# A change to a kernel

A Trainium2 kernel in raw Bass. Each change is traced through the code before it is run; then its result is given, and at the end why.

## The inputs

From the reference program:

~~~python
kernel_name = 'mk_conv_preact_d2_conv_nchw256_r4_9e6244'
_drawn_inputs = setup_inputs
def setup_inputs(seed: int=0):
    np.random.seed(seed)
    _w = jnp.asarray
    def _rec_inputs():
        import jax
        import jax.numpy as jnp
        _gk = jax.random.key(seed)
        x = -0.000125 + 0.9999 * jax.random.normal(jax.random.fold_in(_gk, 1), (2, 64, 64, 64), jnp.float32)
        return x
    x = _rec_inputs()
    def _L0_conv_setup():
        import jax, jax.numpy as jnp
        import numpy as np
        B, N, D = (2, 64, 64)
        key = jax.random.key(seed)
        ks = jax.random.split(key, 9)
        s = 1.0 / np.sqrt(D)
        return {'pair_repr': jax.random.normal(ks[0], (B, N, N, D), dtype=jnp.float32), 'Wa': jax.random.uniform(ks[1], (D, D), jnp.float32, -s, s), 'ba': jax.random.uniform(ks[2], (D,), jnp.float32, -s, s), 'Wb': jax.random.uniform(ks[3], (D, D), jnp.float32, -s, s), 'bb': jax.random.uniform(ks[4], (D,), jnp.float32, -s, s), 'Wg': jax.random.uniform(ks[5], (D, D), jnp.float32, -s, s), 'bg': jax.random.uniform(ks[6], (D,), jnp.float32, -s, s), 'Wo': jax.random.uniform(ks[7], (D, D), jnp.float32, -s, s), 'bo': jax.random.uniform(ks[8], (D,), jnp.float32, -s, s)}
    _L0_conv_all = _L0_conv_setup()
    _L0_conv_in = {k: v for k, v in _L0_conv_all.items() if k in ('Wa', 'ba', 'Wb', 'bb', 'Wg', 'bg', 'Wo', 'bo')}
    del _L0_conv_all
    def _L1_conv_setup():
        import jax, jax.numpy as jnp
        import numpy as np
        from jax import lax
        B, C, H, W = (8, 64, 32, 32)
        KS = 4
        key = jax.random.key(seed)
        x = jax.random.normal(key, (B, C, H, W), dtype=jnp.float32)
        k1 = jnp.array([1.0, 3.0, 3.0, 1.0], dtype=jnp.float32)
        k2 = jnp.outer(k1, k1)
        k2 = k2 / k2.sum() * 4.0
        filt = jnp.broadcast_to(k2[None, None, :, :], (C, 1, KS, KS)).astype(jnp.float32)
        return {'x': x, 'filt': filt}
    _L1_conv_all = _L1_conv_setup()
    _L1_conv_in = {k: v for k, v in _L1_conv_all.items() if k in ('filt',)}
    del _L1_conv_all
    return {'x': x, 'L0_conv_Wa': _L0_conv_in['Wa'], 'L0_conv_ba': _L0_conv_in['ba'], 'L0_conv_Wb': _L0_conv_in['Wb'], 'L0_conv_bb': _L0_conv_in['bb'], 'L0_conv_Wg': _L0_conv_in['Wg'], 'L0_conv_bg': _L0_conv_in['bg'], 'L0_conv_Wo': _L0_conv_in['Wo'], 'L0_conv_bo': _L0_conv_in['bo'], 'L1_conv_filt': _L1_conv_in['filt']}
def setup_inputs(seed=0):
    import zlib
    import numpy as np
    out = dict(_drawn_inputs(seed))
    spreads = {}
    factors = {}
    for name, (base, spread) in spreads.items():
        noise = np.random.default_rng([zlib.crc32(name.encode()), seed]).standard_normal(out[name].shape)
        drawn = base * np.exp(spread * noise) if base else spread * noise
        out[name] = jnp.asarray(drawn.astype(out[name].dtype))
    for name, factor in factors.items():
        out[name] = (out[name] * factor).astype(out[name].dtype)
    return out
~~~

## The kernel

This version passes the check below. Lines that stand in the diff are not repeated here, as marked.

~~~python
import numpy as np
import concourse.bass as bass
from concourse import mybir
from contextlib import ExitStack
WAVES = 4
ROWS = 8
CH = 4
TAPS = 16
def place():
    p = np.arange(128)
    return p // 8, p % 8
def mask_columns():
    p = np.arange(128)
# ... lines 14 to 21 stand in the diff
    wg, wb, wo = (np.concatenate([m] * 2, axis=0) for m in (Wg, Wb, Wo))
    cols = np.tile(np.stack([ba[order], bg], axis=1), (2, 1))
    rows = np.tile(np.concatenate([bb, bo])[None, :], (128, 1))
    channel = 16 * np.arange(WAVES)[None, :] + place()[0][:, None]
    taps = filt.reshape(64, TAPS)[channel].reshape(128, WAVES * TAPS)
    return [wa, wg, wb, wo, cols, rows, taps]
def preact_pair_mix_blur(nc, x, params, out):
    fp32 = mybir.dt.float32
    ALU = mybir.AluOpType
    ACT = mybir.ActivationFunctionType
    B, C, H, D = x.shape
    UNITS = 2 * WAVES
    LAST = WAVES - 1
    EPS = 1e-5
    def slab_view(image, w, b):
        return image[b, 16 * w:16 * w + 16, :, :].rearrange("c (q r) d -> (c q) (r d)", r=ROWS)
    ctx = ExitStack()
    with ctx:
        def sb(name, shape):
            return ctx.enter_context(nc.sbuf_tensor(name, shape, fp32))
        def pb(name, shape):
            return ctx.enter_context(nc.psum_tensor(name, shape, fp32))
# ... lines 44 to 51 stand in the diff
        bo = brow[:, D:2 * D].rearrange("p (n d) -> p n d", n=1)
        ftap = ftap.rearrange("p (w a b) -> p w a b", w=WAVES, a=4)
        xs = sb("xs", [128, WAVES, 2, ROWS, D])
        gn = sb("gn", [128, WAVES, ROWS, 2, D])
        xb = sb("xb", [128, WAVES, 2, ROWS, D])
        rt = sb("rt", [128, WAVES, ROWS * 128])
        at = sb("at", [128, 2, 2, CH, D])
        bsb = sb("bsb", [128, 2, 2, CH, D])
# ... lines 60 to 66 stand in the diff
        mv = sb("mv", [128, 2, WAVES, 2, 2])
        minus = sb("minus", [128, 2, 2, WAVES, 2])
        nmu = minus[:, :, 0, :, :]
        dev = sb("dev", [128, 2, WAVES, 2])
# ... lines 71 to 77 stand in the diff
        taps = terms[:, :, 0, 0:4]
        tsum = sb("tsum", [128, WAVES])
        diag = sb("diag", [128, 4, 128])
        half = sb("half", [128, 4])
        warm = sb("warm", [128, 1])
        zeros = sb("zeros", [128, 128])
# ... lines 84 to 98 stand in the diff
        b_done, bsb_ready = sem("b_done"), sem("bsb_ready")
# ... lines 100 to 106 stand in the diff
        right_ready = sem("right_ready")
        add_done, y_dve = sem("add_done"), sem("y_dve")
        last_base, last_sum, last_shift = sem("last_base"), sem("last_sum"), sem("last_shift")
        block = ctx.enter_context(nc.Block())
        XJOBS = [range(0, 1), range(1, 2), range(2, 4)]
        X1JOB = len(XJOBS)
        def nth(job, step):
            return 2 * job + step + 1
        def job_of(tile, job):
            k, ws = (0, XJOBS[job]) if job < X1JOB else (1, range(job - X1JOB, job - X1JOB + 1))
            cols = tile[:, k, ws.start:ws.stop]
            return cols.rearrange("p w b -> p (w b)") if len(cols.shape) == 3 else cols.rearrange("p w b s -> p (w b) s")
        def both_of(job):
            k, ws = (0, XJOBS[job]) if job < X1JOB else (1, range(job - X1JOB, job - X1JOB + 1))
            return minus[:, k, :, ws.start:ws.stop, :].rearrange("p s w b -> p s (w b)")
        def columns(job):
            return 2 * len(XJOBS[job]) if job < X1JOB else 2
        def unit_of(wave, n):
            return wave.rearrange("p (r t n x) -> p n t r x", r=ROWS, t=2, n=2)[:, n]
        def by_row(half):
            return half.rearrange("p t (r x) -> p t r x", r=ROWS)
        def rows_of(wave, n):
            return wave.rearrange("p (i r q) -> p i r q", r=ROWS, q=8)[:, :, 4 * n:4 * n + 4, :]
        def by_image(bank):
            return bank.rearrange("p (r i q) -> p i r q", r=4, q=8)
        @block.sync
        def _(sp):
            def load(w, b):
                sp.dma_start(xs[:, w, b, :, :].rearrange("p r d -> p (r d)"),
                             slab_view(x, w, b)).then_inc(xs_in[w][b], 16)
            load(0, 0)
            load(0, 1)
            sp.dma_start(par[:, 0:MASKS], params[:, 0:MASKS]).then_inc(masks_in, 16)
            sp.dma_start(par[:, MASKS:], params[:, MASKS:]).then_inc(params_in, 16)
            for w in range(1, WAVES):
                for b in range(2):
                    load(w, b)
            def store(w, b):
                sp.dma_start(slab_view(out, w, b),
                             y[:, w, b, :, :].rearrange("p r d -> p (r d)")).then_inc(stored, 16)
            for w in range(LAST):
# ... lines 148 to 155 stand in the diff
        def _(pool):
            own_steps = [0]
            def link(ins):
                own_steps[0] += 1
                ins.then_inc(pool_step, 1)
                pool.wait_ge(pool_step, own_steps[0])
            def inverse_root(job):
                pool.wait_ge(veps_ready, job + 1)
                nc.gpsimd.tensor_tensor(job_of(rstd, job), job_of(veps, job), half[:, 0:columns(job)],
                                        ALU.pow).then_inc(rstd_done, 1)
# ... lines 166 to 171 stand in the diff
                if w < LAST:
                    link(last)
                    last = nc.gpsimd.tensor_scalar(coef[:, w, :, 0], coef[:, w, :, 0], 1.0, 1.0, ALU.add, ALU.mult)
                last.then_inc(coef_ready, 1)
            def filter_base(w):
                pool.wait_ge(coef_ready, w + 1)
                nc.gpsimd.tensor_scalar(y[:, w, 0, :, :], x1[:, w, 0, 0:ROWS, 0:D], coef[:, w, 0, 0:1], beta[:, w, 0:1],
                                        ALU.mult, ALU.add).then_inc(base0_ready, 1)
            def normalise(w):
                for b in range(2):
                    last = nc.gpsimd.tensor_scalar(gn[:, w, :, b, :], xs[:, w, b, :, :], nmu[:, 0, w, b:b + 1],
                                                   rstd[:, 0, w, b:b + 1], ALU.add, ALU.mult)
                last.then_inc(gn_ready, 1)
            def add_bo(w):
                for b in range(2):
                    pool.wait_ge(xs_in[w][b], 16)
                    nc.gpsimd.tensor_tensor(xb[:, w, b, :, :], xs[:, w, b, :, :],
                                            bo.broadcast_to([128, ROWS, D]), ALU.add).then_inc(xb_ready, 1)
            def add_product(w, b, k):
                n = 2 * w + b
                pool.wait_ge(prod_ready, 2 * n + k + 1)
                return nc.gpsimd.tensor_tensor(y[:, w, b, :, :], y[:, w, b, :, :], prod[:, n % 2, k, :, :], ALU.add)
            def add_products(w, b):
                pool.wait_ge(right_ready, 2 * w + b + 1)
                link(add_product(w, b, 0))
                add_product(w, b, 1).then_inc(add_done, 1)
            nc.gpsimd.memset(half[:], -0.5).then_inc(half_set, 1)
            pool.wait_ge(half_set, 1)
            inverse_root(0)
            pool.wait_ge(params_in, 16)
            pool.wait_ge(gn0_ready, 2)
            add_bo(0)
            inverse_root(1)
            pool.wait_ge(rstd_done, 2)
            normalise(1)
            add_bo(1)
            pool.wait_ge(taps_ready, 1)
            for k in range(4):
                last = nc.gpsimd.tensor_scalar(diag[:, k, :], ident, taps[:, LAST, k:k + 1], 0.0, ALU.mult, ALU.add)
            last.then_inc(diag_ready, 1)
            add_bo(2)
            inverse_root(2)
# ... lines 214 to 222 stand in the diff
            filter_base(1)
            add_products(1, 0)
            add_products(1, 1)
            filter_coefs(2)
            filter_base(2)
            add_products(2, 0)
            pool.wait_ge(right_ready, 6)
            link(add_product(2, 1, 0))
            filter_coefs(LAST)
            add_product(2, 1, 1).then_inc(add_done, 1)
        @block.scalar
        def _(act):
            act.wait_ge(half_set, 1)
            nc.scalar.activation(warm[:], half[:, 0:1], ACT.Sigmoid)
            def transposed_out(w, n):
                act.wait_ge(t_done, 2 * w + n + 1)
                nc.scalar.activation(rows_of(rt[:, w, :], n), by_image(ps_ot[:, n, :]), ACT.Copy).then_inc(rt_ready, 1)
            def a_out(g):
                act.wait_ge(a_done, g + 1)
                if g >= 2:
                    act.wait_ge(ab_done, g - 1)
                nc.scalar.activation(at[:, g % 2, :, :, :].rearrange("p b c j -> p b (c j)"), ps_ag[:, :, 0:256],
                                     ACT.Identity, bias=bcol[:, 0:1]).then_inc(at_ready, 1)
            def gate_out(g):
                act.wait_ge(g_done, g + 1)
                if g >= 2:
# ... lines 249 to 265 stand in the diff
                act.wait_ge(halo_ready, w + 1)
                if n >= 2:
                    act.wait_ge(add_done, n - 1)
                nc.scalar.activation(prod[:, n % 2, k, :, :], x1[:, w, b, 1:ROWS + 1, k:D + k], ACT.Copy,
                                     scale=coef[:, w, b, k + 2:k + 3]).then_inc(prod_ready, 1)
            transposed_out(0, 0)
            act.wait_ge(params_in, 16)
            for g in range(UNITS):
                w, n = divmod(g, 2)
# ... lines 275 to 280 stand in the diff
                    if w >= 2:
                        filter_base1(w - 2)
                else:
                    if w >= 2:
                        filter_product(w - 2, 1, 0)
                    if w + 1 < WAVES:
                        transposed_out(w + 1, 0)
                        transposed_out(w + 1, 1)
# ... lines 289 to 313 stand in the diff
            def link(ins):
                steps[0] += 1
                ins.then_inc(dve_step, 1)
                dve.wait_ge(dve_step, steps[0])
            def x_part(w, b):
                dve.wait_ge(xs_in[w][b], 16)
                return nc.vector.bn_stats(part[:, 0, w, b, :], xs[:, w, b, :, :].rearrange("p r d -> p (r d)"))
            def x1_part(w):
                dve.wait_ge(x1_ready, 2 * w + 2)
                for b in range(2):
                    last = nc.vector.bn_stats(part[:, 1, w, b, :], x1[:, w, b, 0:ROWS, 0:D])
                link(last)
            def aggregate(job):
                for n in range(columns(job)):
                    last = nc.vector.bn_aggr(job_of(mv, job)[:, n, :], job_of(part, job)[:, n, :])
# ... lines 329 to 352 stand in the diff
                if g >= 2:
                    dve.wait_ge(ab_done, g - 1)
                nc.vector.tensor_tensor(
                    bsb[:, g % 2, :, :, :],
                    ps_ab[:, :, 256:512].rearrange("p b (c l) -> p b c l", l=D),
                    bb.broadcast_to([128, 2, CH, D]), ALU.add).then_inc(bsb_ready, 1)
            def z_out(g):
                w, n = divmod(g, 2)
                dve.wait_ge(gate_ready, g + 1)
                dve.wait_ge(ab_done, g + 1)
                nc.vector.tensor_tensor(unit_of(zt[:, w, :], n), by_row(ps_ab[:, :, 0:256]), by_row(gate[:, g % 2, :, :]),
                                        ALU.mult).then_inc(zt_ready, 1)
            def x1_out(w, b):
                if b == 0:
                    dve.wait_ge(o_done, w + 1)
                dve.wait_ge(xb_ready, 2 * w + b + 1)
                nc.vector.tensor_tensor(x1[:, w, b, 0:ROWS, 0:D], ps_ot[:, b, :].rearrange("p (r d) -> p r d", d=D),
                                        xb[:, w, b, :, :], ALU.add).then_inc(x1_ready, 1)
# ... lines 371 to 379 stand in the diff
                link(nc.vector.scalar_tensor_tensor(yw, x1[:, LAST, 0, row:ROWS + row, col:D + col],
                                                    taps[:, LAST, k:k + 1], yw, ALU.mult, ALU.add))
            nc.vector.memset(zeros[:], 0.0).then_inc(zeros_set, 1)
            for b in range(2):
                last = x_part(0, b)
            link(last)
            aggregate(0)
            deviation(0)
            variance(0)
            dve.wait_ge(rstd_done, 1)
            dve.wait_ge(minus_ready, 1)
            for n in range(2):
                for b in range(2):
                    last = nc.vector.tensor_scalar(gn[:, 0, 4 * n:4 * n + 4, b, :], xs[:, 0, b, 4 * n:4 * n + 4, :],
                                                   nmu[:, 0, 0, b:b + 1], rstd[:, 0, 0, b:b + 1], ALU.add, ALU.mult)
                last.then_inc(gn0_ready, 1)
            x_part(1, 0)
            dve.wait_ge(t_done, 2)
            nc.vector.tensor_copy(rows_of(rt[:, 0, :], 1), by_image(ps_ot[:, 1, :])).then_inc(rt0_dve, 1)
            link(x_part(1, 1))
            aggregate(1)
            x_part(2, 0)
            deviation(1)
            dve.wait_ge(params_in, 16)
            for b in range(2):
                nc.vector.tensor_copy(terms[:, :, b, 0:4].rearrange("p w (a b) -> p w a b", b=2), ftap[:, :, 1:4:2, 1:4:2])
            nc.vector.tensor_reduce(tsum[:], ftap[:, :, 1:4:2, 1:4:2], mybir.AxisListType.XY, ALU.add).then_inc(taps_ready, 1)
            dve.wait_ge(taps_ready, 1)
            for g in range(UNITS):
                w, n = divmod(g, 2)
                if g == 0:
                    variance(1)
                    b_out(0)
                    x_part(2, 1)
                    x_part(3, 0)
                    z_out(0)
                elif g == 1:
                    link(x_part(3, 1))
                    b_out(1)
# ... lines 419 to 474 stand in the diff
                n = columns(job)
                pe.wait_ge(to_stat, nth(job, step))
# ... lines 477 to 490 stand in the diff
                    pe.wait_ge(gn0_ready, n + 1)
                else:
                    pe.wait_ge(gn_ready, w)
                    if w >= 2:
                        pe.wait_ge(x1_ready, 2 * w - 2)
                for r in range(4):
                    last = nc.tensor.matmul(
                        ps_ot[:, n, 128 * r:128 * r + 128].rearrange("p (x t q) -> p t x q", t=2, q=8),
                        gn[:, w, 4 * n + r, :, :].rearrange("p b d -> p (b d)"),
                        ident.rearrange("p (t x q) -> p t x q", t=2, q=8), start=True, stop=True, is_transpose=True)
                last.then_inc(t_done, 1)
            def unit_images(g, b, t):
                w, n = divmod(g, 2)
                return rt[64 * b:64 * b + 64, w, 512 * n:512 * n + 512].rearrange(
                    "p (c t r q) -> p t c r q", c=CH, t=2, q=8)[:, t]
            def product_a(g):
                w = g // 2
                if g == 0:
                    pe.wait_ge(rt0_dve, 1)
                pe.wait_ge(rt_ready, 2 * w + 1)
                if g >= 1:
                    pe.wait_ge(gate_ready, g)
                for b in range(2):
                    for t in range(2):
                        last = nc.tensor.matmul(
                            ps_ag[64 * t:64 * t + 64, b, 0:256].rearrange("p (c j) -> p c j", c=CH),
                            W_A[64 * b:64 * b + 64, :],
                            unit_images(g, b, t).rearrange("p c r q -> p c (r q)"), start=True, stop=True)
                last.then_inc(a_done, 1)
            def product_b(g):
                if g >= 1:
                    pe.wait_ge(zt_ready, g)
                for c in range(CH):
                    for b in range(2):
                        for t in range(2):
                            last = nc.tensor.matmul(
                                ps_ab[64 * t:64 * t + 64, b, 256 + 64 * c:320 + 64 * c],
                                unit_images(g, b, t)[:, c].rearrange("p r q -> p (r q)"), W_B[64 * b:64 * b + 64, :],
                                start=True, stop=True)
                last.then_inc(b_done, 1)
            def product_g(g):
                pe.wait_ge(at_ready, g + 1)
                for b in range(2):
                    for t in range(2):
                        m = 64 * (b ^ t)
                        last = nc.tensor.matmul(
                            ps_ag[m:m + 64, t, 256:512].rearrange("p (r c q) -> p c r q", r=ROWS, q=8),
                            W_G[64 * b:64 * b + 64, :], unit_images(g, b, t), start=True, stop=True)
                last.then_inc(g_done, 1)
            def product_ab(g):
                pe.wait_ge(at_ready, g + 1)
                pe.wait_ge(bsb_ready, g + 1)
                for c in range(CH):
                    for b in range(2):
                        for t in range(2):
                            m, k = 64 * (b ^ t), slice(64 * t, 64 * t + 64)
                            last = nc.tensor.matmul(
                                ps_ab[m:m + 64, t, 0:256].rearrange("p (r c q) -> p c r q", r=ROWS, q=8)[:, c],
                                bsb[k, g % 2, b, c, :],
                                at[k, g % 2, b, c, :].rearrange("p (r q) -> p r q", q=8), start=True, stop=True)
                last.then_inc(ab_done, 1)
            def product_o(w):
                pe.wait_ge(zt_ready, 2 * w + 2)
                if w == LAST:
                    pe.wait_ge(x1_ready, 2 * LAST)
                else:
                    pe.wait_ge(rt_ready, 2 * w + 3)
                for r in range(ROWS):
                    for h in range(2):
                        for t in range(2):
                            last = nc.tensor.matmul(
                                ps_ot[64 * t:64 * t + 64, h ^ t, 64 * r:64 * r + 64],
                                zt[64 * h:64 * h + 64, w, 128 * r + 64 * t:128 * r + 64 * t + 64],
                                W_O[64 * h:64 * h + 64, :], start=True, stop=True)
# ... lines 565 to 574 stand in the diff
                    ps_ag[:, 0, :].rearrange("p (r d) -> p r d", d=D)[:, rows, cols], diag[:, k, :],
                    x1[:, LAST, 1, rows.start + row:rows.stop + row, cols.start + col:cols.stop + col],
                    start=(k == 0), stop=(k == 2 and rows.stop - rows.start == 1))
            pe.wait_ge(zeros_set, 1)
            idle_products(10)
            pe.wait_ge(masks_in, 16)
            stat_product(0, 0)
            idle_products(2)
            stat_product(0, 1)
            idle_products(7)
            transposes(0, 0)
            transposes(0, 1)
            idle_products(4)
            pe.wait_ge(params_in, 16)
            for g in range(UNITS):
                w, n = divmod(g, 2)
                product_a(g)
                if g == 0:
                    stat_product(1, 0)
                    product_b(g)
                    stat_product(1, 1)
# ... lines 596 to 632 stand in the diff
            pe.wait_ge(pad_ready, WAVES)
            last_product(1, slice(0, ROWS), slice(D - 1, D))
            pe.wait_ge(halo_ready, WAVES)
            last_product(3, *every)
            last_product(2, slice(ROWS - 1, ROWS), slice(0, D)).then_inc(last_sum, 1)
def kernel(x, L0_conv_Wa, L0_conv_ba, L0_conv_Wb, L0_conv_bb, L0_conv_Wg, L0_conv_bg, L0_conv_Wo, L0_conv_bo,
           L1_conv_filt):
    import concourse.bacc as _bacc
    from concourse.bass_utils import run_bass_kernel_spmd as _run
    given = [np.asarray(a) for a in (L0_conv_Wa, L0_conv_ba, L0_conv_Wb, L0_conv_bb, L0_conv_Wg, L0_conv_bg,
                                     L0_conv_Wo, L0_conv_bo, L1_conv_filt)]
    arrays = {
        "x": np.ascontiguousarray(x),
        "params": np.ascontiguousarray(np.concatenate(mask_columns() + parameter_columns(*given), axis=1)),
    }
    nc = _bacc.Bacc("TRN2", target_bir_lowering=False, num_devices=1)
    args = [nc.dram_tensor(n, a.shape, mybir.dt.from_np(a.dtype), kind="ExternalInput").ap()
            for n, a in arrays.items()]
    out = nc.dram_tensor("out", arrays["x"].shape, mybir.dt.float32, kind="ExternalOutput").ap()
    preact_pair_mix_blur(nc, *args, out)
    return _run(nc, [arrays], core_ids=[0]).results[0]["out"]
~~~

## The check

Each version is built for the chip and then run in the instruction-level simulator with its race detector on. The run must end, and the outputs must be finite and agree with the reference within bounds. A version can fail by a data race, a semaphore race, a deadlock, NaN or inf, wrong values, a read of memory that it has not written, or a refusal by the build. The simulator fills memory that was never written with NaN and refuses most reads of bytes that still belong to an earlier tile.

## Change 1, to the kernel above

~~~diff
--- before.py
+++ after.py
@@ -14,8 +14,8 @@
     c, q = place()
     average = (c[:, None] // 2 == c[None, :] // 2) / 16.0
     above = (p[:, None] == p[None, :] + 1) & (q[None, :] != 7)
-    last = (q == 7)[:, None]
-    return [m.astype(np.float32) for m in (average, np.eye(128), above, last)]
+    bottom = average * (q == 7)[None, :]
+    return [m.astype(np.float32) for m in (average, np.eye(128), above, bottom)]
 def parameter_columns(Wa, ba, Wb, bb, Wg, bg, Wo, bo, filt):
     order = (8 * np.arange(8)[None, :] + np.arange(8)[:, None]).reshape(64)
     wa = np.concatenate([Wa[:, order]] * 2, axis=0)
@@ -44,8 +44,8 @@
         def sem(name):
             return ctx.enter_context(nc.semaphore(name))
         par = sb("par", [128, params.shape[1]])
-        ends = np.cumsum([0, 128, 128, 128, 1, 64, 64, 64, 64, 2, 2 * D, WAVES * TAPS]).tolist()
-        average, ident, above, last_row, W_A, W_G, W_B, W_O, bcol, brow, ftap = (
+        ends = np.cumsum([0, 128, 128, 128, 128, 64, 64, 64, 64, 2, 2 * D, WAVES * TAPS]).tolist()
+        average, ident, above, bottom, W_A, W_G, W_B, W_O, bcol, brow, ftap = (
             par[:, a:b] for a, b in zip(ends, ends[1:]))
         MASKS = ends[2]
         bb = brow[:, 0:D].rearrange("p (b n d) -> p b n d", b=1, n=1)
@@ -60,7 +60,7 @@
         gate = sb("gate", [128, 2, 2, 256])
         zt = sb("zt", [128, WAVES, ROWS * 128])
         x1 = sb("x1", [128, WAVES, 2, ROWS + 1, D + 1])
-        x1b = sb("x1b", [128, 2, ROWS, D])
+        x1b = sb("x1b", [128, ROWS, D])
         y = sb("y", [128, WAVES, 2, ROWS, D])
         prod = sb("prod", [128, 2, 2, ROWS, D])
         part = sb("part", [128, 2, WAVES, 2, 6])
@@ -71,7 +71,6 @@
         square = sb("square", [128, 2, WAVES, 2])
         veps = sb("veps", [128, 2, WAVES, 2])
         rstd = sb("rstd", [128, 2, WAVES, 2])
-        mu_last = sb("mu_last", [128, WAVES, 2])
         coef = sb("coef", [128, WAVES, 2, 5])
         terms = sb("terms", [128, WAVES, 2, 5])
         beta = coef[:, :, :, 4]
@@ -84,15 +83,18 @@
         ps_ag = pb("ps_ag", [128, 2, 512])
         ps_ab = pb("ps_ab", [128, 2, 512])
         ps_ot = pb("ps_ot", [128, 2, 512])
-        ps_h = pb("ps_h", [128, 512])
+        ps_f = pb("ps_f", [128, 512])
         ps_s = pb("ps_s", [128, 512])
+        MEANS, SQUARES, COPY = 0, 16, 24
+        def below(w):
+            return (ps_ot[:, 0, 0:2 * D] if w == LAST else ps_f[:, 0:2 * D]).rearrange("p (b d) -> p b d", b=2)
         masks_in, params_in = sem("masks_in"), sem("params_in")
         xs_in = [[sem(f"xs_in{w}_{b}") for b in range(2)] for w in range(WAVES)]
         stored = sem("stored")
         half_set, zeros_set = sem("half_set"), sem("zeros_set")
         dve_step, pool_step = sem("dve_step"), sem("pool_step")
         to_stat, stat_done, veps_ready = sem("to_stat"), sem("stat_done"), sem("veps_ready")
-        minus_ready, nmu_ready = sem("minus_ready"), sem("nmu_ready")
+        minus_ready = sem("minus_ready")
         rstd_done, gn0_ready, gn_ready, xb_ready = sem("rstd_done"), sem("gn0_ready"), sem("gn_ready"), sem("xb_ready")
         t_done, rt_ready, rt0_dve = sem("t_done"), sem("rt_ready"), sem("rt0_dve")
         a_done, at_ready = sem("a_done"), sem("at_ready")
@@ -100,7 +102,7 @@
         g_done, gate_ready = sem("g_done"), sem("gate_ready")
         ab_done, zt_ready = sem("ab_done"), sem("zt_ready")
         o_done, x1_ready = sem("o_done"), sem("x1_ready")
-        taps_ready, diag_ready = sem("taps_ready"), sem("diag_ready")
+        taps_ready, diag_ready, nt_ready = sem("taps_ready"), sem("diag_ready"), sem("nt_ready")
         pad_ready, halo_done, halo_ready = sem("pad_ready"), sem("halo_done"), sem("halo_ready")
         coef_ready, prod_ready = sem("coef_ready"), sem("prod_ready")
         base0_ready, base1_ready = sem("base0_ready"), sem("base1_ready")
@@ -148,8 +150,8 @@
                 for b in range(2):
                     sp.wait_ge(add_done, 2 * w + b + 1)
                     store(w, b)
-            for n, b in enumerate((1, 0)):
-                sp.wait_ge(y_dve, n + 1)
+            for b in range(2):
+                sp.wait_ge(y_dve, b + 1)
                 store(LAST, b)
             sp.wait_ge(stored, 16 * 2 * WAVES)
         @block.gpsimd
@@ -166,6 +168,7 @@
             def filter_coefs(w):
                 inverse_root(X1JOB + w)
                 pool.wait_ge(rstd_done, X1JOB + w + 1)
+                pool.wait_ge(nt_ready, w + 1)
                 last = nc.gpsimd.tensor_tensor(
                     coef[:, w, :, :], terms[:, w, :, :],
                     rstd[:, 1, w, :].rearrange("p (b o) -> p b o", o=1).broadcast_to([128, 2, 5]), ALU.mult)
@@ -214,9 +217,9 @@
             pool.wait_ge(rstd_done, 3)
             normalise(2)
             normalise(3)
+            add_bo(3)
             filter_coefs(0)
             filter_base(0)
-            add_bo(3)
             add_products(0, 0)
             add_products(0, 1)
             filter_coefs(1)
@@ -249,17 +252,20 @@
                     act.wait_ge(zt_ready, g - 1)
                 nc.scalar.activation(gate[:, g % 2, :, :], ps_ag[:, :, 256:512], ACT.Sigmoid, bias=bcol[:, 1:2]).then_inc(gate_ready, 1)
             def halo_out(w):
-                act.wait_ge(nmu_ready, w + 1)
                 act.wait_ge(halo_done, w + 1)
-                below = ps_h[:, 0:2 * D].rearrange("p (b d) -> p b d", b=2)
-                for b in range(2):
-                    last = nc.scalar.activation(x1[:, w, b, ROWS, 0:D], below[:, b, :], ACT.Identity,
-                                                bias=mu_last[:, w, b:b + 1])
-                last.then_inc(halo_ready, 1)
+                nc.scalar.activation(x1[:, w, :, ROWS, 0:D], below(w), ACT.Copy).then_inc(halo_ready, 1)
+                act.wait_ge(minus_ready, X1JOB + w + 1)
+                nc.scalar.activation(x1[:, w, :, :, D],
+                                     nmu[:, 1, w, :].rearrange("p (b r) -> p b r", r=1).broadcast_to([128, 2, ROWS + 1]),
+                                     ACT.Copy, scale=-1.0).then_inc(pad_ready, 1)
+                nc.scalar.activation(terms[:, w, :, 4], nmu[:, 1, w, :], ACT.Copy,
+                                     scale=tsum[:, w:w + 1]).then_inc(nt_ready, 1)
             def filter_base1(w):
                 act.wait_ge(coef_ready, w + 1)
-                nc.scalar.activation(y[:, w, 1, :, :], x1[:, w, 1, 0:ROWS, 0:D], ACT.Identity, bias=beta[:, w, 1:2],
-                                     scale=coef[:, w, 1, 0:1]).then_inc(base1_ready, 1)
+                if w >= 1:
+                    act.wait_ge(right_ready, 2 * w)
+                nc.scalar.activation(ps_f[:].rearrange("p (r d) -> p r d", d=D), x1[:, w, 1, 0:ROWS, 0:D], ACT.Identity,
+                                     bias=beta[:, w, 1:2], scale=coef[:, w, 1, 0:1]).then_inc(base1_ready, 1)
             def filter_product(w, b, k):
                 n = 2 * w + b
                 act.wait_ge(coef_ready, w + 1)
@@ -275,6 +281,7 @@
                 a_out(g)
                 if n == 0:
                     if w >= 2:
+                        halo_out(w - 2)
                         filter_product(w - 2, 0, 0)
                         filter_product(w - 2, 0, 1)
                     gate_out(g)
@@ -289,25 +296,24 @@
                     gate_out(g)
                     if w >= 2:
                         filter_product(w - 2, 1, 1)
-                    if w >= 1:
-                        halo_out(w - 1)
+            halo_out(LAST - 1)
+            act.wait_ge(x1_ready, 2 * LAST + 1)
+            nc.scalar.activation(y[:, LAST, 0, :, :], x1[:, LAST, 0, 0:ROWS, 0:D], ACT.Copy,
+                                 scale=taps[:, LAST, 0:1]).then_inc(last_base, 1)
             filter_product(LAST - 1, 0, 0)
             filter_product(LAST - 1, 0, 1)
             filter_base1(LAST - 1)
             filter_product(LAST - 1, 1, 0)
+            halo_out(LAST)
             filter_product(LAST - 1, 1, 1)
-            act.wait_ge(x1_ready, 2 * WAVES)
-            nc.scalar.activation(y[:, LAST, 0, :, :], x1[:, LAST, 0, 0:ROWS, 0:D], ACT.Copy,
-                                 scale=taps[:, LAST, 0:1]).then_inc(last_base, 1)
-            halo_out(LAST)
             act.wait_ge(halo_ready, WAVES)
+            act.wait_ge(nt_ready, WAVES)
             act.wait_ge(add_done, 2 * LAST - 1)
-            nc.scalar.activation(prod[:, 0, 0, :, :], x1[:, LAST, 0, 1:ROWS + 1, 0:D], ACT.Copy,
-                                 scale=taps[:, LAST, 2:3]).then_inc(last_shift, 1)
+            nc.scalar.activation(prod[:, 0, 0, :, :], x1[:, LAST, 0, 1:ROWS + 1, 0:D], ACT.Identity,
+                                 bias=terms[:, LAST, 0, 4:5], scale=taps[:, LAST, 2:3]).then_inc(last_shift, 1)
             act.wait_ge(coef_ready, WAVES)
-            for b in (1, 0):
-                nc.scalar.activation(x1b[:, b, :, :], x1[:, LAST, b, 0:ROWS, 0:D], ACT.Identity,
-                                     bias=beta[:, LAST, b:b + 1]).then_inc(last_base, 1)
+            nc.scalar.activation(x1b[:], x1[:, LAST, 1, 0:ROWS, 0:D], ACT.Identity,
+                                 bias=beta[:, LAST, 1:2]).then_inc(last_base, 1)
         @block.vector
         def _(dve):
             steps = [0]
@@ -329,24 +335,18 @@
                 last.then_inc(to_stat, 1)
             def deviation(job):
                 n = columns(job)
+                mean = ps_s[:, MEANS:MEANS + n]
                 dve.wait_ge(stat_done, nth(job, 0))
-                nc.vector.tensor_scalar(both_of(job), ps_s[:, 0:16].rearrange("p (s n) -> p s n", s=2)[:, :, 0:n],
+                nc.vector.tensor_scalar(both_of(job), ps_s[:, MEANS:MEANS + 16].rearrange("p (s n) -> p s n", s=2)[:, :, 0:n],
                                         -1.0, None, ALU.mult).then_inc(minus_ready, 1)
-                if job >= X1JOB:
-                    w = job - X1JOB
-                    nc.vector.tensor_scalar(terms[:, w, :, 4], ps_s[:, 0:n], tsum[:, w:w + 1], -1.0, ALU.mult, ALU.mult)
-                    nc.vector.tensor_scalar(mu_last[:, w, :], ps_s[:, 0:n], last_row, None, ALU.mult).then_inc(nmu_ready, 1)
-                    nc.vector.tensor_copy(
-                        x1[:, w, :, :, D],
-                        ps_s[:, 0:n].rearrange("p (b r) -> p b r", r=1).broadcast_to([128, 2, ROWS + 1])).then_inc(pad_ready, 1)
-                nc.vector.tensor_tensor(job_of(dev, job), job_of(mv, job)[:, :, 0], ps_s[:, 0:n], ALU.subtract)
-                link(nc.vector.tensor_tensor(ps_s[:, 24:24 + n], job_of(mv, job)[:, :, 0], ps_s[:, 0:n], ALU.subtract))
-                nc.vector.tensor_tensor(job_of(square, job), job_of(dev, job), ps_s[:, 24:24 + n],
+                nc.vector.tensor_tensor(job_of(dev, job), job_of(mv, job)[:, :, 0], mean, ALU.subtract)
+                link(nc.vector.tensor_tensor(ps_s[:, COPY:COPY + n], job_of(mv, job)[:, :, 0], mean, ALU.subtract))
+                nc.vector.tensor_tensor(job_of(square, job), job_of(dev, job), ps_s[:, COPY:COPY + n],
                                         ALU.mult).then_inc(to_stat, 1)
             def variance(job):
                 n = columns(job)
                 dve.wait_ge(stat_done, nth(job, 1))
-                nc.vector.scalar_tensor_tensor(job_of(veps, job), ps_s[:, 16:16 + n], EPS, both_of(job)[:, 1, :],
+                nc.vector.scalar_tensor_tensor(job_of(veps, job), ps_s[:, SQUARES:SQUARES + n], EPS, both_of(job)[:, 1, :],
                                                ALU.add, ALU.subtract).then_inc(veps_ready, 1)
             def b_out(g):
                 dve.wait_ge(b_done, g + 1)
@@ -371,9 +371,9 @@
             def filter_right(w, b):
                 dve.wait_ge((base0_ready, base1_ready)[b], w + 1)
                 dve.wait_ge(pad_ready, w + 1)
-                yw = y[:, w, b, :, :]
-                nc.vector.scalar_tensor_tensor(yw, x1[:, w, b, 0:ROWS, 1:D + 1], coef[:, w, b, 1:2], yw, ALU.mult,
-                                               ALU.add).then_inc(right_ready, 1)
+                base = (y[:, w, 0, :, :], ps_f[:].rearrange("p (r d) -> p r d", d=D))[b]
+                nc.vector.scalar_tensor_tensor(y[:, w, b, :, :], x1[:, w, b, 0:ROWS, 1:D + 1], coef[:, w, b, 1:2], base,
+                                               ALU.mult, ALU.add).then_inc(right_ready, 1)
             def last_tap(k):
                 row, col = k // 2, k % 2
                 yw = y[:, LAST, 0, :, :]
@@ -419,56 +419,51 @@
                     aggregate(2)
                     z_out(1)
                 elif n == 0:
-                    if g == 2:
-                        deviation(2)
-                    if w >= 2:
-                        variance(X1JOB + w - 2)
+                    job = 2 if g == 2 else X1JOB + w - 2
+                    deviation(job)
+                    variance(job)
                     b_out(g)
-                    if w >= 2:
-                        filter_right(w - 2, 0)
-                    if g == 2:
-                        variance(2)
                     x1_out(w - 1, 0)
                     x1_out(w - 1, 1)
+                    if w >= 2:
+                        filter_right(w - 2, 0)
                     z_out(g)
+                else:
+                    b_out(g)
                     if w >= 2:
                         filter_right(w - 2, 1)
-                else:
                     x1_part(w - 1)
-                    b_out(g)
                     aggregate(X1JOB + w - 1)
-                    deviation(X1JOB + w - 1)
                     z_out(g)
+            deviation(X1JOB + LAST - 1)
             variance(X1JOB + LAST - 1)
             job = X1JOB + LAST
             x1_out(LAST, 0)
             x1_out(LAST, 1)
-            filter_right(LAST - 1, 0)
             x1_part(LAST)
             aggregate(job)
-            filter_right(LAST - 1, 1)
+            filter_right(LAST - 1, 0)
             deviation(job)
+            dve.wait_ge(last_base, 1)
             dve.wait_ge(pad_ready, WAVES)
-            dve.wait_ge(last_base, 1)
             last_tap(1)
             variance(job)
+            filter_right(LAST - 1, 1)
             dve.wait_ge(halo_ready, WAVES)
             last_tap(3)
+            dve.wait_ge(last_shift, 1)
+            yw = y[:, LAST, 0, :, :]
+            link(nc.vector.tensor_tensor(yw, yw, prod[:, 0, 0, :, :], ALU.add))
             dve.wait_ge(rstd_done, job + 1)
+            nc.vector.scalar_tensor_tensor(yw, yw, rstd[:, 1, LAST, 0:1], x1[:, LAST, 0, 0:ROWS, 0:D], ALU.mult,
+                                           ALU.add).then_inc(y_dve, 1)
             dve.wait_ge(last_base, 2)
             dve.wait_ge(last_sum, 1)
             nc.vector.scalar_tensor_tensor(y[:, LAST, 1, :, :], ps_ag[:, 0, :].rearrange("p (r d) -> p r d", d=D),
-                                           rstd[:, 1, LAST, 1:2], x1b[:, 1, :, :], ALU.mult,
-                                           ALU.add).then_inc(y_dve, 1)
-            dve.wait_ge(last_shift, 1)
-            yw = y[:, LAST, 0, :, :]
-            link(nc.vector.tensor_tensor(yw, yw, prod[:, 0, 0, :, :], ALU.add))
-            dve.wait_ge(last_base, 3)
-            nc.vector.scalar_tensor_tensor(yw, yw, rstd[:, 1, LAST, 0:1], x1b[:, 0, :, :], ALU.mult,
-                                           ALU.add).then_inc(y_dve, 1)
+                                           rstd[:, 1, LAST, 1:2], x1b[:], ALU.mult, ALU.add).then_inc(y_dve, 1)
         @block.tensor
         def _(pe):
-            def idle_products(n, bank=ps_h):
+            def idle_products(n, bank=ps_ab[:, 0, :]):
                 for _ in range(n):
                     nc.tensor.matmul(bank[:, 0:128], zeros[:], zeros[:], start=True, stop=True)
             def stat_product(job, step):
@@ -477,14 +472,12 @@
                 if step == 0:
                     if job >= 1:
                         pe.wait_ge(veps_ready, job)
-                    nc.tensor.matmul(ps_s[:, 0:16].rearrange("p (s n) -> p s n", s=2)[:, :, 0:n], average,
+                    nc.tensor.matmul(ps_s[:, MEANS:MEANS + 16].rearrange("p (s n) -> p s n", s=2)[:, :, 0:n], average,
                                      job_of(mv, job).rearrange("p n s -> p s n"), start=True,
                                      stop=True).then_inc(stat_done, 1)
                 else:
                     pe.wait_ge(minus_ready, job + 1)
-                    if job >= X1JOB:
-                        pe.wait_ge(pad_ready, job - X1JOB + 1)
-                    nc.tensor.matmul(ps_s[:, 16:16 + n], average, job_of(square, job), start=True,
+                    nc.tensor.matmul(ps_s[:, SQUARES:SQUARES + n], average, job_of(square, job), start=True,
                                      stop=True).then_inc(stat_done, 1)
             def transposes(w, n):
                 if w == 0:
@@ -565,10 +558,12 @@
                 last.then_inc(o_done, 1)
             def halo(w):
                 pe.wait_ge(x1_ready, 2 * w + 2)
-                if w >= 1:
-                    pe.wait_ge(halo_ready, w)
-                below = ps_h[:, 0:2 * D].rearrange("p (b d) -> p b d", b=2)
-                nc.tensor.matmul(below, above, x1[:, w, :, 0, 0:D], start=True, stop=True).then_inc(halo_done, 1)
+                pe.wait_ge(to_stat, nth(X1JOB + w, 0))
+                if 1 <= w < LAST:
+                    pe.wait_ge(right_ready, 2 * w)
+                mean = mv[:, 1, w, :, 0].rearrange("p (b d) -> p b d", d=1).broadcast_to([128, 2, D])
+                nc.tensor.matmul(below(w), above, x1[:, w, :, 0, 0:D], start=True, stop=False)
+                nc.tensor.matmul(below(w), bottom, mean, start=False, stop=True).then_inc(halo_done, 1)
             def last_product(k, rows, cols):
                 row, col = k // 2, k % 2
                 return nc.tensor.matmul(
@@ -596,37 +591,35 @@
                     product_g(g)
                     product_ab(g)
                 elif n == 0:
-                    if g == 2:
-                        stat_product(2, 0)
-                    else:
-                        stat_product(X1JOB + w - 2, 1)
+                    job = 2 if g == 2 else X1JOB + w - 2
+                    stat_product(job, 0)
+                    if w >= 2:
+                        halo(w - 2)
                     product_b(g)
-                    if g == 2:
-                        stat_product(2, 1)
+                    stat_product(job, 1)
                     product_o(w - 1)
                     product_g(g)
                     product_ab(g)
                 else:
-                    if w >= 1:
-                        halo(w - 1)
                     product_b(g)
                     if w + 1 < WAVES:
                         transposes(w + 1, 0)
                         transposes(w + 1, 1)
                     product_g(g)
-                    if w >= 1:
-                        stat_product(X1JOB + w - 1, 0)
                     product_ab(g)
+            stat_product(X1JOB + LAST - 1, 0)
+            halo(LAST - 1)
             idle_products(2, ps_ot[:, 0, :])
+            product_o(LAST)
             stat_product(X1JOB + LAST - 1, 1)
-            product_o(LAST)
-            halo(LAST)
+            idle_products(6, ps_ab[:, 0, :])
             every = slice(0, ROWS), slice(0, D)
             pe.wait_ge(diag_ready, 1)
             pe.wait_ge(gate_ready, UNITS)
             pe.wait_ge(x1_ready, 2 * WAVES)
             last_product(0, *every)
             stat_product(X1JOB + LAST, 0)
+            halo(LAST)
             last_product(1, slice(0, ROWS), slice(0, D - 1))
             stat_product(X1JOB + LAST, 1)
             last_product(2, slice(0, ROWS - 1), slice(0, D))
~~~

### Trace

1. The hunks, in order.
   - `mask_columns`: `last` [128,1] becomes `bottom` [128,128].
   - `ends` and its names follow, 1 becoming 128.
   - `x1b` loses its image axis, and `mu_last` goes.
   - Bank `ps_h` becomes `ps_f`, and `below(w)` picks `ps_f` or `ps_ot[:, 0]`.
   - `nmu_ready` goes and `nt_ready` comes.
   - Stores of the last wave go image 0 first.
   - Pool: `filter_coefs` waits on `nt_ready`, and `add_bo(3)` moves up.
   - Scalar: `halo_out` takes over the pad column of `x1` and `terms[...,4]`; `filter_base1` writes `ps_f`; the tail is reordered.
   - Vector: `deviation` is thinner, `filter_right` reads `ps_f`, the loop and tail are reordered.
   - Tensor: idle products go to `ps_ab`, the halo gets a second matmul, and stat products move to even `g`.

2. Layout. The masks are now 4×128 columns, and `ends` starts 128,128,128,128. `MASKS = ends[2]` is 256, covering `average` and `ident`. `above` and `bottom` arrive under `params_in`, which the tensor queue waits on before its `g` loop, hence before any halo. PSUM is 2+2+2+1+1 = 8 banks. SBUF per partition gains 508 bytes in `par` and loses 2048 in `x1b`.

3. Is the new halo value right? `bottom[p,m]` is `average[p,m]` where `q[m]` is 7. The product with `mv[:,1,w,:,0]`, broadcast to [128,2,64], puts the group mean on rows with q=7. `above` is zero in exactly those columns. The old code added `mu_last` there, so the value is the same. The first matmul has `start=True, stop=False`, the next `start=False, stop=True`, with nothing between them in that bank. The Trainium skill's PSUM page says a matmul without the first flag adds where the bit is set, which the first one did.
   `mv` for job 3+w is complete: `pe.wait_ge(to_stat, nth(X1JOB + w, 0))`, which is 7 for w=0 and 13 for w=3.

4. Stat jobs. `to_stat` counts twice per job.
   - g=2: `deviation(2)`, `variance(2)` meet `stat_product(2,0)`, then `product_b(2)`, then `stat_product(2,1)`. `product_b(2)` needs `zt_ready` 2, from g=1.
   - g=3: `aggregate(3)` raises `to_stat` to 7.
   - g=4: the tensor queue runs `stat_product(3,0)`, `halo(0)`, `product_b(4)` (`zt_ready` 4, from g=3), `stat_product(3,1)`. The vector queue's `variance(3)` needs these.
   The removed `pad_ready` wait protected the pad's read of `ps_s`. That read is gone: the pad now comes from `nmu`. The remaining reads of the mean end before the `square` that raises `to_stat` for step 1. Step 0 of the next job waits for `veps_ready`, so bank `ps_s` never has two engines.

5. Scalar inputs in `halo_out`. It waits `minus_ready, X1JOB + w + 1`: 4 for w=0, raised by `deviation(3)`. `nmu` holds −mean; scale −1.0 gives the pad, and scale `tsum` gives −mean·tsum, as before. `tsum` was finished before `dve.wait_ge(taps_ready, 1)`, earlier on the vector queue than `deviation(3)`. `filter_product` with k=1 reads pad column D while waiting on `halo_ready` and `coef_ready`: could the pad be unfinished? `coef_ready` w+1 follows Pool's wait on `nt_ready`, raised by the activation behind the pad one. The skill's TensorE page calls the scalar queue strict FIFO, and the new chain passes through that later instruction's completion. It closes.

6. Cycles, middle trip g=4. Scalar: `a_out(4)`, `halo_out(0)`, both products of image 0, `gate_out(4)`, `filter_base1(0)`. The products need `coef_ready` 1. Pool needs `veps_ready` 4, from `variance(3)`, and `nt_ready` 1. Neither needs `gate_out(4)`; `stat_product(3,1)` precedes `product_g(4)`. Vector `filter_right(0,0)` needs `base0_ready` 1, which follows Pool's coefficients. At g=5 `filter_right(0,1)` needs `base1_ready` 1, behind `gate_out(4)`, which needs `product_g(4)`; that needs only `product_o(1)` (`zt_ready` 4, `rt_ready` 5) and `at_ready`. No cycle appears. Moving `add_bo(3)` forward adds only input loads ahead of it.

7. Bank `ps_f`. Writers are the halo matmuls and `filter_base1`; readers are `halo_out` and `filter_right(w,1)`. `halo(1)` at g=6 waits `right_ready` 2, raised by `filter_right(0,1)` at g=5. `halo(2)`, after the loop, waits for 4, raised at g=7. `filter_base1(w)` follows `halo_done` through `halo_out(w)`, and its `coef_ready` proves that the read of the halo completed. `filter_right` waits `base1_ready` and takes one PSUM input, the other being SBUF. No pair is unordered.

8. Idle products and `ps_ot`. The early ones in `ps_ab[:,0]` precede every user. The six late ones follow `product_o(LAST)`, which waits `zt_ready` 8, so `z_out(7)` has read the bank. The two in `ps_ot[:,0]` follow `halo(2)`, which waited `x1_ready` 6, so `x1_out(2,*)` has finished. `halo(LAST)` waits `x1_ready` 8, after both reads of `ps_ot`; `stop` for `ps_ag` is untouched because the bank differs.

9. Tail progress. Vector: `deviation(5)`, `variance(5)`. `stat_product(5,1)` sits behind `product_o(3)`, which needs `zt_ready` 8 and `x1_ready` 6, both earlier. Then `x1_out(3,*)`, `aggregate(6)`, and `filter_right(2,0)` needing Pool's `filter_base(2)`. Pool needs `right_ready` 4 and `prod_ready` 8, from g=7, and `nt_ready` 3 from `halo_out(2)`. Scalar then waits `x1_ready` 7 and runs the image 0 base, `filter_product(2,0,*)`, `filter_base1(2)`, `filter_product(2,1,0)` with `add_done` 4. `halo_out(3)` needs `halo_done` 4 (`to_stat` 13) and `minus_ready` 7, which `deviation(6)` raises before the vector queue waits on `pad_ready` 4. `add_done` 5 follows `filter_right(2,0)` and `prod_ready` 10, both earlier. `filter_right(2,1)` gives `right_ready` 6 to Pool. Everything is reachable.

10. Last wave values. Image 0: y holds taps 0, 1 and 3; `prod[:,0,0]` holds tap 2 plus `terms[...,4]`; the final operation multiplies by `rstd` and adds `x1`. Formerly `x1b` carried `x1 + beta`, beta being that term times `rstd`, so the result is equal. `prod[:,0,0]` is overwritten after `add_done` 5, its last reader. `last_base` now counts 2: the base, then `x1b`, matching the waits for 1 and 2. `y_dve` 1 is image 0, matching the store loop.

11. Pad writes beside other accesses: `last_product(1, ..., slice(0, D - 1))` reads columns 1 to 63 while column 64 may be written; the last column is read only after `pe.wait_ge(pad_ready, WAVES)`. The bytes are disjoint.

12. No fault was found. The riskiest access is `ps_f`, shared by three engines; `pe.wait_ge(right_ready, 2 * w)` in `halo`, with `base1_ready` and the `coef_ready` chain, closes it. The forecast is that the version passes.

Verdict before the run: it passes the check (chance of passing: 90 in 100).

### Result

The version passed the check.

## Why change 1 passed

A near version failed with a data race:

~~~text
PsumBankConflict: PSUM bank conflict (core 0): Activation READ(ps_ot) and the earlier PE WRITE(ps_ot) both use PSUM bank 4, partitions 0-31, and nothing orders them: the earlier instruction is PE instruction #33 and engine Activation is only synchronized with PE instructions through #25.
Prior Instruction I-594 :  PE Matmult out=[dt.float32@ps_ot_set:[[1024, 128], [1, 128]]] in=[dt.float32@zeros_set:[[128, 128], [1, 128]], dt.float32@zeros_set:[[128, 128], [1, 128]]] start_tensor_calc=True stop_tensor_calc=True tile_size=(128, 128) tile_position=(0, 0) 
[cut]
~~~

From that version to this one (the hunks that bear on the fault; 8 others are left out):

~~~diff
--- before.py
+++ after.py
@@ -463,5 +464,5 @@
         @block.tensor
         def _(pe):
-            def idle_products(n, bank=ps_ot[:, 0, :]):
+            def idle_products(n, bank=ps_ab[:, 0, :]):
                 for _ in range(n):
                     nc.tensor.matmul(bank[:, 0:128], zeros[:], zeros[:], start=True, stop=True)
~~~

The most fragile place is the choice of bank for the idle products. `idle_products(n, bank=ps_ab[:, 0, :])` keeps it right. The four issued after `transposes(0, 1)` write a bank that nothing reads until `b_out(0)`. That read waits on `b_done`, raised by `product_b(0)` later on the tensor queue.

The near version had `bank=ps_ot[:, 0, :]`. Counting printed tensor instructions gives 10 + 1 + 2 + 1 + 7 = 21 before the transposes. `transposes(0, 0)` is 22 to 25 and `transposes(0, 1)` is 26 to 29. The four idle products are 30 to 33.

The message's "PE instruction #33" is then the last of them, and "through #25" is what `t_done` 1 covers. The reader is likely `transposed_out(0, 0)`, reading `ps_ot[:, 0]`; the message does not name it. Nothing made the idle products wait for that read. They also overwrite transposed columns (effect on values not run).

The rule comes from the message and from the Trainium skill's PSUM page: two engines on one bank and quadrant must be ordered.

The later `idle_products(2, ps_ot[:, 0, :])` is safe because `halo(LAST - 1)` before it waits for `x1_ready` 6, after the `x1_out(2, ...)` reads.

On a chip. No chip run of this version is shown, and a pass in the simulator leaves that open.

The trace in hindsight. Step 8 decided it: "The early ones in `ps_ab[:,0]` precede every user" is the property the near version lacked. It names no reader, but the first is `b_out(0)`, behind `b_done`.

Step 2 is false in one place: "`ends` starts 128,128,128,128". Those are widths; `ends` starts 0, 128, 256, 384, 512, so `ends[2]` is still 256.

Step 5 takes completion of earlier scalar work from strict FIFO; the Trainium skill states completion in order only for matmuls. The simulator pass settles the ordering of `ps_f` and the tail's progress for the checker only. No step rested on left-out lines.

To carry over. When warm-up matmuls are moved to another PSUM bank, check every call, including one placed after a real producer, for another engine still reading that bank.
